# A change to a kernel

A Trainium2 kernel in raw Bass. Each change is traced through the code before it is run; then its result is given, and at the end why.

## The inputs

From the reference program:

~~~python
kernel_name = 'mk_seq_preln_d1_jaxref_r4_23cd35'
~~~

The reference program's inputs, by name, type and shape:

~~~text
L0_attn_u: float32 [16, 512, 256]
L0_attn_in_proj_w: float32 [1288, 256]
L0_attn_conv_w: float32 [768, 1, 4]
L0_attn_conv_b: float32 [768]
L0_attn_dt_bias: float32 [8]
L0_attn_A_log: float32 [3, 8]
L0_attn_D: float32 [8]
L0_attn_norm_w: float32 [512]
L0_attn_out_proj_w: float32 [256, 512]
L0_ffn_fast_b: float32 [16, 16]
L0_ffn_w_fc: float32 [1024, 256]
L0_ffn_w_proj: float32 [256, 1024]
L0_ffn_u: float32 [1024, 16]
L0_ffn_v: float32 [16, 256]
L0_ffn_gate: float32 []
~~~

## The kernel

This version passes the check below. Parts that the changes do not touch are left out, as marked.

~~~python
from contextlib import ExitStack
import numpy as np
import concourse.bass as bass
from concourse import mybir
ALU = mybir.AluOpType
ACT = mybir.ActivationFunctionType
F32 = mybir.dt.float32
F16 = mybir.dt.float16
BF16 = mybir.dt.bfloat16
I32 = mybir.dt.int32
AX_X = mybir.AxisListType.X
P = 128
DM = 256
KD = DM // P
T = 512
NC = T // P
DI = 512
NH, HD = 8, 64
# ... lines 19 to 28 left out
FLOOR = -104.0
ABOVE = -30000.0
HI, LO = 0, 1
# ... lines 32 to 34 left out
NDT = 25
# ... lines 36 to 40 left out
def build(nc, u, in_proj_w, conv_w, conv_b, dt_bias, A_log, D, norm_w, out_proj_w,
          fast_b, w_fc, w_proj, lr_u, lr_v, gate, out):
    S = u.shape[0]
    with ExitStack() as ctx:
# ... lines 45 to 51 left out
        ps_t = [bank("ps_t0"), bank("ps_t1")]
# ... lines 53 to 56 left out
        def half(b, n):
            return b[:, :].bitcast(F16)[:, 0:n]
# ... lines 59 to 67 left out
        NR = 3 * NC * NH
# ... lines 69 to 73 left out
        dtb = sb("dtb", [P, NH])
        alog = sb("alog", [P, 3, NH])
        aexp = sb("aexp", [P, 3, NH])
        a_neg = sb("a_neg", [P, NH])
# ... lines 78 to 80 left out
        u_in = sb("u_in", [P, 1])
# ... lines 82 to 99 left out
        xnT = sb("xnT", [P, 2, KD, T], F16)
        dtw = sb("dtw", [P, 9, NC, NH])
        dt_ = sb("dt_", [P, 2, NC, NH])
        ecs = sb("ecs", [P, 2, 2, NC, NH])
        ede = sb("ede", [P, 2, NC, NH])
        cp3 = sb("cp3", [P, NC, 3, NH], BF16)
        cT = sb("cT", [NR, 2, P], BF16)
        ncT = sb("ncT", [NR, 2, P], BF16)
# ... lines 108 to 111 left out
        Gm = sb("Gm", [P, NC, P])
        tok = sb("tok", [P, 6, DI])
# ... lines 114 to 127 left out
        ygT = sb("ygT", [P, 2, 2, DI // P, P], F16)
# ... lines 129 to 176 left out
        xT_ready, xhT_copied, xlT_copied = sem("xT_ready"), sem("xhT_copied"), sem("xlT_copied")
        dt_mm, dt_mm2, dt_step, dt_exp = sem("dt_mm"), sem("dt_mm2"), sem("dt_step"), sem("dt_exp")
        proj_done, acc_init, conv_step, xc_done, z_done = (
            sem("proj_done"), sem("acc_init"), sem("conv_step"), sem("xc_done"), sem("z_done"))
        bt_mm, bt_copied, g_mm, g_done = sem("bt_mm"), sem("bt_copied"), sem("g_mm"), sem("g_done")
        d_mm, l_done, m_done = sem("d_mm"), sem("l_done"), sem("m_done")
        xt_mm, xdt_done, xst_done = sem("xt_mm"), sem("xdt_done"), sem("xst_done")
        intra_mm, inter_mm, state_mm = sem("intra_mm"), sem("inter_mm"), sem("state_mm")
        ti_done, ti2_done, h_done, hd_done = sem("ti_done"), sem("ti2_done"), sem("h_done"), sem("hd_done")
        y_done, ssq_done, rv_step, yg_done, ygh_done, ygl_done = (
            sem("y_done"), sem("ssq_done"), sem("rv_step"), sem("yg_done"), sem("ygh_done"), sem("ygl_done"))
        yT_mm, yT_copied, o_mm, x2_done = sem("yT_mm"), sem("yT_copied"), sem("o_mm"), sem("x2_done")
        st2_done, mv2_done, rv2_step, xn2_done = sem("st2_done"), sem("mv2_done"), sem("rv2_step"), sem("xn2_done")
        x2h_done, x2l_done, x2T_mm, x2T_copied = sem("x2h_done"), sem("x2l_done"), sem("x2T_mm"), sem("x2T_copied")
# ... lines 191 to 211 left out
        def at(s, n, k):
            return s * n + (k + 1)
# ... lines 214 to 258 left out
        def _(pool):
# ... lines 260 to 298 left out
            def x_state(s, q, c):
                if c == 0:
                    pool.wait_ge(dt_exp, at(s, 3, 2))
                pool.wait_ge(xdt_done, at(s, 2 * NC, 2 * c))
                nc.gpsimd.tensor_tensor(
                    Xst[:, c % 2].rearrange("p (h d) -> p h d", h=NH), Xdt[:, c % 2].rearrange("p (h d) -> p h d", h=NH),
                    ede[:, q, c].unsqueeze(2).to_broadcast([P, NH, HD]), ALU.mult).then_inc(xst_done, 1)
            def decay_state(s, q, c):
                pool.wait_ge(h_done, at(s, NC - 1, c - 1))
                nc.gpsimd.tensor_tensor(
                    hd[:, :].rearrange("p (h d) -> p h d", h=NH), hst[:, (c - 1) % 2].rearrange("p (h d) -> p h d", h=NH),
                    ecs[:, q, 1, c].unsqueeze(2).to_broadcast([P, NH, HD]), ALU.mult).then_inc(hd_done, 1)
            def add_skip(s, c):
                pool.wait_ge(ti_done, at(s, NC - 1, c - 1))
                pool.wait_ge(xdt_done, at(s, 2 * NC, 2 * c + 1))
                nc.gpsimd.tensor_tensor(ti2[:, :], ti[:, :], XD[:, c % 2], ALU.add).then_inc(ti2_done, 1)
            def rms(s, c):
                pool.wait_ge(ssq_done, at(s, NC, c))
                nc.gpsimd.tensor_tensor(rv[:, 0, c:c + 1], ssq[:, c:c + 1], epsd[:, :], ALU.add).then_inc(rv_step, 1)
                pool.wait_ge(rv_step, at(s, 3 * NC, 3 * c))
                nc.gpsimd.tensor_tensor(rv[:, 1, c:c + 1], rv[:, 0, c:c + 1], mhalf[:, 0:1], ALU.pow).then_inc(rv_step, 1)
                pool.wait_ge(rv_step, at(s, 3 * NC, 3 * c + 1))
                nc.gpsimd.tensor_tensor(rv[:, 2, c:c + 1], rv[:, 1, c:c + 1], g_gate[:, :], ALU.mult).then_inc(rv_step, 1)
            def gate_low(s, c):
                pool.wait_ge(ygh_done, at(s, NC, c))
                nc.gpsimd.tensor_tensor(ygl[:, c % 2], yg[:, c % 2], ygh[:, c % 2], ALU.subtract).then_inc(ygl_done, 1)
            def stats2(s, c):
                pool.wait_ge(mv2_done, at(s, NC, c))
                nc.gpsimd.tensor_tensor(rv2[:, 0, c:c + 1], mv2[:, c, 1:2], epsb[:, 0:1], ALU.add).then_inc(rv2_step, 1)
# ... lines 328 to 331 left out
            def low2(s, c):
                pool.wait_ge(x2h_done, at(s, NC, c))
                nc.gpsimd.tensor_tensor(x2l[:, c % 2], xn2[:, c % 2], x2h[:, c % 2], ALU.subtract).then_inc(x2l_done, 1)
            def relu_low(s, j):
                pool.wait_ge(rh_done, at(s, NJ, j))
                nc.gpsimd.tensor_tensor(rT[:, LO, j], r2[:, j % 2], rT[:, HI, j], ALU.subtract).then_inc(rl_done, 1)
            def result(s, q, c):
                pool.wait_ge(ot_done, at(s, NC, c))
                if c >= 2:
                    pool.wait_ge(stored[c % 2], (s * (NC // 2) + c // 2) * 16)
                nc.gpsimd.tensor_tensor(ob[:, c % 2], ot[:, c % 2], x2[:, q, c], ALU.add).then_inc(ob_done, 1)
            def results_stored(s):
                for done in stored:
# ... lines 345 to 350 stand in the diff
                    relu_low(s - 1, 1)
                if nxt:
# ... lines 353 to 385 stand in the diff
                    relu_low(s, j)
                for c in range(NC):
                    result(s, q, c)
# ... lines 389 to 397 left out
        def _(act):
            n = [0]
            def step(ins):
                n[0] += 1
                ins.then_inc(prep_act, 1)
# ... lines 403 to 421 left out
            for g, (_, w, high, _, sc) in enumerate(groups):
# ... lines 423 to 425 left out
                else:
                    step(nc.scalar.activation(high, prep_banks[g % NB][:, 0:w], ACT.Copy, scale=sw[:, sc:sc + 1]))
            assert n[0] == ACT_GROUPS
            step(nc.scalar.activation(w_o[:, HI, :, :].rearrange("p a b -> p (a b)"),
                                      wo32.rearrange("p a b -> p (a b)"), ACT.Copy, scale=sw[:, 2:3]))
            assert n[0] == ACT_ALL
            def input_high(s):
# ... lines 433 to 442 stand in the diff
            def decays(s, q):
                act.wait_ge(dt_step, at(s, NDT, 18))
                nc.scalar.activation(ecs[:, q], ps_t[1][:, 0:2 * NC * NH].rearrange("p (a c h) -> p a c h", a=2, c=NC),
                                     ACT.Exp).then_inc(dt_exp, 1)
                nc.scalar.activation(ede[:, q], dtw[:, 6], ACT.Exp).then_inc(dt_exp, 1)
            def conv_init(s, k):
                m = CONV_ORDER[k]
                act.wait_ge(proj_done, at(s, len(PROJ), PROJ.index(("c", m))))
                if k >= 4:
                    act.wait_ge(xc_done, at(s, NM, k - 4))
                nc.scalar.activation(acc[:, k % 4], proj_banks[PROJ.index(("c", m)) % NPB][:, :], ACT.Identity,
                                     scale=cwu[:, m, 3:4], bias=cb[:, m:m + 1]).then_inc(acc_init, 1)
# ... lines 455 to 457 left out
            def gate_silu(s, c):
                act.wait_ge(proj_done, at(s, len(PROJ), PROJ.index(("z", c))))
                nc.scalar.activation(sz[:, c], proj_banks[PROJ.index(("z", c)) % NPB][:, :], ACT.Silu,
                                     scale=u_in[:, :]).then_inc(z_done, 1)
# ... lines 462 to 467 stand in the diff
                    k = 2 * c + g
                    if k >= 2:
                        act.wait_ge(m_done, at(s, 2 * NC, k - 2))
                nc.scalar.activation(Lb[:, g], d_banks[g][:, :], ACT.Exp).then_inc(l_done, 1)
            def state_copy(s):
                act.wait_ge(state_mm, at(s, NC - 1, 0))
                nc.scalar.activation(hst[:, 0], ps_i[:, :], ACT.Copy).then_inc(h_done, 1)
            def square(s, c):
                act.wait_ge(y_done, at(s, NC, c))
                nc.scalar.activation(ysq[:, :], yb[:, c % 2], ACT.Square, accum_out=ssq[:, c:c + 1]).then_inc(ssq_done, 1)
            def gate_high(s, c):
                act.wait_ge(yg_done, at(s, NC, c))
                nc.scalar.activation(ygh[:, c % 2], yg[:, c % 2], ACT.Copy).then_inc(ygh_done, 1)
            def high2(s, c):
                act.wait_ge(xn2_done, at(s, NC, c))
                nc.scalar.activation(x2h[:, c % 2], xn2[:, c % 2], ACT.Copy).then_inc(x2h_done, 1)
            def copy2(s, q, c):
                act.wait_ge(x2T_mm, at(s, NC, c))
                nc.scalar.activation(xn2T[:, q, :, :, c * P:(c + 1) * P],
                                     half(ps_t[1], 2 * KD * P).rearrange("p (a b t) -> p a b t", a=2, b=KD),
                                     ACT.Copy).then_inc(x2T_copied, 1)
            def relu(s, j):
                act.wait_ge(up_mm, at(s, NJ, j))
                nc.scalar.activation(r[:, j % 2], ps_f[:, :], ACT.Relu, scale=u_relu[:, :]).then_inc(r_done, 1)
            def relu_high(s, j):
                act.wait_ge(r2_done, at(s, NJ, j))
                nc.scalar.activation(rT[:, HI, j], r2[:, j % 2], ACT.Copy).then_inc(rh_done, 1)
# ... lines 495 to 503 stand in the diff
                conv_init(s, 4)
                gate_silu(s, 0)
                if ffn:
                    high2(s - 1, 3)
# ... lines 508 to 517 stand in the diff
                    relu_high(s - 1, 0)
# ... lines 519 to 570 stand in the diff
                for j in range(NJ):
                    relu(s, j)
# ... lines 573 to 579 stand in the diff
            with act.Fori(0, S // 2 - 1) as i:
                round_(i * 2 + 1, 1)
                round_(i * 2 + 2, 0)
            round_(S - 1, 1, nxt=False)
            finish(S - 1, 1)
        @block.vector
        def _(dve):
            n = [0]
            def step(ins):
                n[0] += 1
                ins.then_inc(prep_dve, 1)
# ... lines 591 to 678 left out
            def input_norm(s, q):
                dve.wait_ge(rs1_step, at(s, 3, 2))
                if type(s) is not int or s:
                    dve.wait_ge(xl_done, at(s - 1, 1, 0))
# ... lines 683 to 734 stand in the diff
                        m = CONV_ORDER[k + a]
                        if d == 1:
                            dve.wait_ge(acc_init, at(s, NM, k + a))
                        else:
                            dve.wait_ge(conv_step, at(s, 3 * NM, 3 * k + 2 * (d - 2) + a))
# ... lines 740 to 748 stand in the diff
                dve.wait_ge(l_done, at(s, 2 * NC, 2 * c + g))
                if c >= 2:
                    dve.wait_ge(intra_mm, at(s, NC, c - 2))
                V.tensor_tensor(Mb[:, 2 * (c % 2) + g], Lb[:, g].rearrange("p (h t) -> p h t", h=4),
                                Gm[:, c].unsqueeze(1).to_broadcast([P, 4, P]), ALU.mult).then_inc(m_done, 1)
            def x_tokens(s, q, c):
# ... lines 755 to 759 left out
                V.tensor_tensor(Xdt[:, c % 2].rearrange("p (h d) -> p h d", h=NH), xt,
                                dt_[:, q, c].unsqueeze(2).to_broadcast([P, NH, HD]), ALU.mult).then_inc(xdt_done, 1)
                V.tensor_tensor(XD[:, c % 2].rearrange("p (h d) -> p h d", h=NH), xt,
                                d_bc[:, :].unsqueeze(2).to_broadcast([P, NH, HD]), ALU.mult).then_inc(xdt_done, 1)
            def from_state(s, q, c):
                dve.wait_ge(inter_mm, at(s, NC - 1, c - 1))
                V.tensor_tensor(ti[:, :].rearrange("p (h d) -> p h d", h=NH), ps_i[:, :].rearrange("p (h d) -> p h d", h=NH),
                                ecs[:, q, 0, c].unsqueeze(2).to_broadcast([P, NH, HD]), ALU.mult).then_inc(ti_done, 1)
            def y_sum(s, c):
                dve.wait_ge(intra_mm, at(s, NC, c))
                if c:
                    dve.wait_ge(ti2_done, at(s, NC - 1, c - 1))
                V.tensor_tensor(yb[:, c % 2], ps_y[:, :], ti2[:, :] if c else XD[:, 0], ALU.add).then_inc(y_done, 1)
            def next_state(s, c):
                dve.wait_ge(state_mm, at(s, NC - 1, c))
                dve.wait_ge(hd_done, at(s, NC - 2, c - 1))
                V.tensor_tensor(hst[:, c % 2], ps_i[:, :], hd[:, :], ALU.add).then_inc(h_done, 1)
            def gated(s, c):
                dve.wait_ge(rv_step, at(s, 3 * NC, 3 * c + 2))
                if c == 0:
# ... lines 780 to 794 stand in the diff
            def norm2(s, q, c):
                dve.wait_ge(rv2_step, at(s, 3 * NC, 3 * c + 2))
                V.tensor_scalar(xn2[:, c % 2], x2[:, q, c], mv2[:, c, 0:1], rv2[:, 2, c:c + 1],
                                ALU.subtract, ALU.mult).then_inc(xn2_done, 1)
            def relu_square(s, j):
                dve.wait_ge(r_done, at(s, NJ, j))
                if j >= 2:
                    dve.wait_ge(rl_done, at(s, NJ, j - 2))
                V.tensor_tensor(r2[:, j % 2], r[:, j % 2], r[:, j % 2], ALU.mult).then_inc(r2_done, 1)
            def down_scale(s, c):
                dve.wait_ge(dn_mm, at(s, NC, c))
                if c >= 2:
                    dve.wait_ge(ob_done, at(s, NC, c - 2))
# ... lines 808 to 818 stand in the diff
                conv(s, 4)
                if ffn:
                    relu_square(s - 1, 0)
                    relu_square(s - 1, 1)
                if nxt:
                    input_stats(s + 1, p)
                if ffn:
                    relu_square(s - 1, 2)
                if nxt:
# ... lines 828 to 880 stand in the diff
                for c in range(NC):
# ... lines 882 to 892 stand in the diff
                round_(i * 2 + 2, 0)
            round_(S - 1, 1, nxt=False)
            finish(S - 1, 1)
        @block.tensor
        def _(pe):
            n = [0]
            def step(ins):
                n[0] += 1
                ins.then_inc(prep_pe, 1)
# ... lines 902 to 930 left out
            for g, (src, _, _, _, _) in enumerate(groups):
# ... lines 932 to 936 left out
                for k, a in enumerate(src):
                    rows = a.shape[0]
# ... lines 939 to 942 left out
            def input_transpose(s, part):
# ... lines 944 to 955 left out
            def dt_product(s):
                pe.wait_ge(xhT_copied, at(s, 1, 0))
                pe.wait_ge(xlT_copied, at(s, 1, 0))
# ... lines 959 to 962 left out
                i.then_inc(dt_mm, 1)
            def cumulate(s):
                pe.wait_ge(dt_step, at(s, NDT, 16))
                a = dtw[:, 8].rearrange("p c h -> p (c h)")
                mm(ps_t[1][:, 0:NC * NH], tri[:, :], a, start=True, stop=True)
                mm(ps_t[1][:, NC * NH:2 * NC * NH], ones[:, :], a, start=True, stop=True).then_inc(dt_mm2, 1)
            def cum_rows(s):
                pe.wait_ge(dt_step, at(s, NDT, 22))
                tr(ps_t[0][:, :].bitcast(BF16)[0:NR, 0:P], cp3[:, :, :, :].rearrange("p a b c -> p (a b c)"),
                   identb[:, :]).then_inc(dt_mm2, 1)
            def project(s, k):
                kind, m = PROJ[k]
                if k >= NPB:
# ... lines 976 to 978 left out
                    else:
# ... lines 980 to 986 stand in the diff
                        pe.wait_ge(ti_done, at(s - 1, NC - 1, NC - 2))
                    else:
                        pe.wait_ge(l_done, at(s - 1, 2 * NC, 2 * NC - 1))
                if kind == "c":
                    i = three(proj_banks[k % NPB][:, :], lambda wp, xp, kk: w_in[:, wp, kk, DI + m * P:DI + (m + 1) * P],
# ... lines 992 to 1002 left out
            def g_product(s):
# ... lines 1004 to 1007 left out
                i.then_inc(g_mm, 1)
            def decay_logs(s, q, c, g):
                if c == 0:
                    pe.wait_ge(dt_step, at(s, NDT, 24))
# ... lines 1012 to 1015 left out
                rows = pick[:, c * NH + 4 * g:c * NH + 4 * g + 4, :]
                for h in range(4):
# ... lines 1018 to 1031 stand in the diff
                    i = tr(ps_t[0][:, m * P:(m + 1) * P], xc[:, m, c * P:(c + 1) * P], ident[:, :])
                i.then_inc(xt_mm, 1)
            def intra(s, c):
                pe.wait_ge(m_done, at(s, 2 * NC, 2 * c + 1))
                pe.wait_ge(xdt_done, at(s, 2 * NC, 2 * c))
# ... lines 1037 to 1047 left out
            def state(s, c):
# ... lines 1049 to 1054 left out
            def gate_transpose(s, c):
# ... lines 1056 to 1062 left out
            def out_product(s, c):
                pe.wait_ge(yT_copied, at(s, NC, c))
                three(ps_t[0][:, 0:DM], lambda wp, xp, k: ygT[:, c % 2, xp, k, :],
                      lambda wp, xp, k: w_o[:, wp, k, :], DI // P).then_inc(o_mm, 1)
# ... lines 1067 to 1074 left out
            def up(s, q, j):
                if j == 0:
                    pe.wait_ge(x2T_copied, at(s, NC, NC - 1))
                else:
                    pe.wait_ge(r_done, at(s, NJ, j - 1))
                three(ps_f[:, :], lambda wp, xp, k: w_up[:, wp, k, j * P:(j + 1) * P],
                      lambda wp, xp, k: xn2T[:, q, xp, k, :], KD).then_inc(up_mm, 1)
            def down(s, c):
# ... lines 1083 to 1088 left out
                for part in (HI, LO):
                    for j in range(NJ):
                        i = mm(down_banks[c % 2][:, 0:DM], rT[:, part, j, c * P:(c + 1) * P], w_dn[:, j, :],
                               start=(part == HI and j == 0), stop=(part == LO and j == NJ - 1))
# ... lines 1093 to 1116 stand in the diff
                project(s, 8)
                if ffn:
                    up(s - 1, p, 1)
                project(s, 9)
                if ffn:
                    up(s - 1, p, 2)
                if ffn:
                    pe.wait_ge(x2_done, at(s - 1, NC, 3))
                else:
# ... lines 1126 to 1206 stand in the diff
                for c in range(NC):
                    down(s, c)
            input_transpose(0, HI)
            pe.wait_ge(xhT_copied, 1)
            input_transpose(0, LO)
# ... lines 1212 to 1239 left out
~~~

## The check

Each version is built for the chip and then run in the instruction-level simulator with its race detector on. The run must end, and the outputs must be finite and agree with the reference within bounds. A version can fail by a data race, a semaphore race, a deadlock, NaN or inf, wrong values, a read of memory that it has not written, or a refusal by the build. The simulator fills memory that was never written with NaN and refuses most reads of bytes that still belong to an earlier tile. The race detector takes semaphore waits and drains, with what follows from them, as order. Queue order serves between TensorE's matmuls and transposes, except in the row-tile case below; on another engine it does not order a compute instruction's write after an earlier compute instruction's read, whatever the distance. It also counts as data races, when nothing orders them, two engines on one PSUM bank and 32-partition quadrant, reads included; two matmuls from different row tiles of one tiling mode into one bank and quadrant; and two Pool instructions in which different Q7 cores both read or both write the same 16 partitions, the cores being counted from each operand's start partition. A wait on an engine's compute instruction covers its earlier compute instructions. Most reads of SBUF or PSUM bytes last written under another tensor's name are refused, padding included.

## Change 1, to the kernel above

~~~diff
--- before.py
+++ after.py
@@ -345,6 +345,7 @@
                     pool.wait_ge(done, (s + 1) * (NC // 2) * 16)
             def round_(s, q, ffn=True, nxt=True):
                 if ffn:
+                    low2(s - 1, 2)
                     stats2(s - 1, 3)
                     low2(s - 1, 3)
                     relu_low(s - 1, 0)
@@ -353,33 +354,37 @@
                     input_stats(s + 1)
                 if ffn:
                     relu_low(s - 1, 2)
-                    relu_low(s - 1, 3)
                 if nxt:
                     input_low(s + 1)
-                if ffn:
+                x_state(s, q, 0)
+                if ffn:
+                    relu_low(s - 1, 3)
                     relu_low(s - 1, 4)
-                    relu_low(s - 1, 5)
-                x_state(s, q, 0)
-                if ffn:
-                    relu_low(s - 1, 6)
-                    relu_low(s - 1, 7)
                 for c in range(NC):
+                    if c == 1 or c == 2:
+                        decay_state(s, q, c)
                     if c:
                         add_skip(s, c)
-                    if c == 1 or c == 2:
-                        decay_state(s, q, c)
+                    if c >= 2:
+                        low2(s, c - 2)
+                    if c == 0 and ffn:
+                        relu_low(s - 1, 5)
+                    rms(s, c)
                     if c < NC - 2:
                         x_state(s, q, c + 1)
-                    rms(s, c)
+                    if c == 0 and ffn:
+                        relu_low(s - 1, 6)
+                        relu_low(s - 1, 7)
+                    if c and ffn:
+                        result(s - 1, 1 - q, c - 1)
+                    gate_low(s, c)
                     if c:
                         stats2(s, c - 1)
-                        low2(s, c - 1)
-                    if ffn:
-                        result(s - 1, 1 - q, c)
-                    gate_low(s, c)
-                if ffn:
+                if ffn:
+                    result(s - 1, 1 - q, 3)
                     results_stored(s - 1)
             def finish(s, q):
+                low2(s, 2)
                 stats2(s, 3)
                 low2(s, 3)
                 for j in range(NJ):
@@ -433,10 +438,10 @@
                 act.wait_ge(xn_done, at(s, NC, NC - 1))
                 nc.scalar.activation(xh[:, :, :].rearrange("p a b -> p (a b)"),
                                      xn[:, :, :].rearrange("p a b -> p (a b)"), ACT.Copy).then_inc(xh_done, 1)
-            def input_copy(s):
-                act.wait_ge(xT_ready, at(s, 2, HI))
-                nc.scalar.activation(xnT[:, HI].rearrange("p a b -> p (a b)"), half(ps_t[1], KD * T),
-                                     ACT.Copy).then_inc(xhT_copied, 1)
+            def input_copy(s, part):
+                act.wait_ge(xT_ready, at(s, 2, part))
+                nc.scalar.activation(xnT[:, part].rearrange("p a b -> p (a b)"), half(ps_t[1], KD * T),
+                                     ACT.Copy).then_inc(xhT_copied if part == HI else xlT_copied, 1)
             def dt_exp_abs(s):
                 act.wait_ge(dt_step, at(s, NDT, 1))
                 nc.scalar.activation(dtw[:, 2], dtw[:, 1], ACT.Exp, scale=-1.0).then_inc(dt_exp, 1)
@@ -462,6 +467,13 @@
             def b_copy(s):
                 act.wait_ge(bt_mm, at(s, 1, 0))
                 nc.scalar.activation(Bt[:, :, :].rearrange("p a b -> p (a b)"), ps_t[0][:, :], ACT.Copy).then_inc(bt_copied, 1)
+            def g_copy(s):
+                act.wait_ge(g_mm, at(s, 1, 0))
+                nc.scalar.activation(Gm[:, :, :].rearrange("p c t -> p (c t)"), ps_t[1][:, :], ACT.Copy).then_inc(g_done, 1)
+            def gate_copy(s, c):
+                act.wait_ge(yT_mm, at(s, NC, c))
+                nc.scalar.activation(ygT[:, c % 2].rearrange("p a b t -> p (a b t)"), half(ps_t[1], 2 * DI),
+                                     ACT.Copy).then_inc(yT_copied, 1)
             def decay_matrix(s, c, g):
                 act.wait_ge(d_mm, at(s, 2 * NC, 2 * c + g))
                 if c or g:
@@ -495,9 +507,13 @@
             def round_(s, q, ffn=True, nxt=True):
                 conv_init(s, 0)
                 if ffn:
+                    gate_copy(s - 1, 3)
+                conv_init(s, 1)
+                if ffn:
+                    high2(s - 1, 2)
+                conv_init(s, 2)
+                if ffn:
                     copy2(s - 1, 1 - q, 2)
-                conv_init(s, 1)
-                conv_init(s, 2)
                 conv_init(s, 3)
                 conv_silu(s, 0)
                 conv_silu(s, 1)
@@ -508,10 +524,9 @@
                 conv_init(s, 5)
                 conv_silu(s, 2)
                 conv_silu(s, 3)
+                gate_silu(s, 1)
                 if ffn:
                     copy2(s - 1, 1 - q, 3)
-                gate_silu(s, 1)
-                if ffn:
                     relu(s - 1, 0)
                 gate_silu(s, 2)
                 if ffn:
@@ -519,52 +534,59 @@
                     relu(s - 1, 1)
                 conv_silu(s, 4)
                 conv_silu(s, 5)
+                gate_silu(s, 3)
                 if ffn:
                     relu_high(s - 1, 1)
                     relu(s - 1, 2)
-                gate_silu(s, 3)
+                b_copy(s)
+                g_copy(s)
+                if nxt:
+                    input_high(s + 1)
                 if ffn:
                     relu_high(s - 1, 2)
                     relu(s - 1, 3)
-                b_copy(s)
+                decay_matrix(s, 0, 0)
                 if ffn:
                     relu_high(s - 1, 3)
+                decay_matrix(s, 0, 1)
+                if ffn:
                     relu(s - 1, 4)
-                decay_matrix(s, 0, 0)
-                if ffn:
                     relu_high(s - 1, 4)
-                    relu(s - 1, 5)
-                decay_matrix(s, 0, 1)
-                if nxt:
-                    input_high(s + 1)
-                if ffn:
-                    relu_high(s - 1, 5)
-                    relu(s - 1, 6)
                 for c in range(NC):
-                    if c == 1 and nxt:
-                        input_copy(s + 1)
+                    if c >= 2:
+                        high2(s, c - 2)
+                    if c < NC - 1:
+                        decay_matrix(s, c + 1, 0)
+                    if c == 2 and nxt:
+                        dt_exp_abs(s + 1)
+                    if c == 0 and ffn:
+                        relu(s - 1, 5)
+                    square(s, c)
+                    if c < NC - 1:
+                        decay_matrix(s, c + 1, 1)
+                    if c:
+                        gate_copy(s, c - 1)
+                    else:
+                        if ffn:
+                            relu_high(s - 1, 5)
+                        if nxt:
+                            input_copy(s + 1, HI)
+                        state_copy(s)
+                        if ffn:
+                            relu(s - 1, 6)
+                            relu_high(s - 1, 6)
+                            relu(s - 1, 7)
+                            relu_high(s - 1, 7)
+                        if nxt:
+                            input_copy(s + 1, LO)
+                    gate_high(s, c)
                     if c == 3 and nxt:
                         decays(s + 1, 1 - q)
-                    if c < NC - 1:
-                        decay_matrix(s, c + 1, 0)
-                    if c == 0 and ffn:
-                        relu_high(s - 1, 6)
-                        relu(s - 1, 7)
-                    if c < NC - 1:
-                        decay_matrix(s, c + 1, 1)
-                    if c == 0 and ffn:
-                        relu_high(s - 1, 7)
-                    if c == 0:
-                        state_copy(s)
-                    square(s, c)
-                    if c:
-                        high2(s, c - 1)
-                    if c > 1:
+                    if c >= 2:
                         copy2(s, q, c - 2)
-                    if c == 2 and nxt:
-                        dt_exp_abs(s + 1)
-                    gate_high(s, c)
             def finish(s, q):
+                gate_copy(s, 3)
+                high2(s, 2)
                 copy2(s, q, 2)
                 high2(s, 3)
                 copy2(s, q, 3)
@@ -573,7 +595,8 @@
                     relu_high(s, j)
             act.wait_ge(prep_dve, DVE_ALL)
             input_high(0)
-            input_copy(0)
+            input_copy(0, HI)
+            input_copy(0, LO)
             dt_exp_abs(0)
             decays(0, 0)
             round_(0, 0, ffn=False)
@@ -683,52 +706,70 @@
                 for c in range(NC):
                     V.tensor_scalar(xn[:, c], x_sb[:, q, c], mv1[:, c, 0:1], rs1s[:, c:c + 1],
                                     ALU.subtract, ALU.mult).then_inc(xn_done, 1)
-            def input_copy(s):
-                dve.wait_ge(xT_ready, at(s, 2, LO))
-                V.tensor_copy(xnT[:, LO].rearrange("p a b -> p (a b)"), half(ps_t[1], KD * T)).then_inc(xlT_copied, 1)
-            def dt_link(s, k, ins):
-                ins.then_inc(dt_step, 1)
-                dve.wait_ge(dt_step, at(s, NDT, k))
             DX, AXX, EX, RX, S1, Q1, DE, PL, A1 = range(9)
             def w(k):
                 return dtw[:, k]
             def heads(t):
                 return t[:, :].unsqueeze(1).to_broadcast([P, NC, NH])
-            def dt_start(s):
-                dve.wait_ge(dt_mm, at(s, 1, 0))
-                dt_link(s, 0, V.scalar_tensor_tensor(
-                    w(DX), ps_t[0][:, 0:NC * NH].rearrange("p (c h) -> p c h", c=NC), u_in[:, :], heads(dtb),
-                    ALU.mult, ALU.add))
-                dt_link(s, 1, V.scalar_tensor_tensor(w(AXX), w(DX), -1.0, w(DX), ALU.mult, ALU.max))
-            def dt_softplus(s, q):
-                dt_link(s, 2, V.tensor_scalar(w(RX), w(DX), 0.0, None, ALU.max))
-                dve.wait_ge(dt_exp, at(s, 3, 0))
-                dt_link(s, 3, V.tensor_scalar(w(S1), w(EX), 2.0, None, ALU.add))
-                dt_link(s, 4, V.reciprocal(w(Q1), w(S1)))
-                dt_link(s, 5, V.tensor_tensor(w(S1), w(EX), w(Q1), ALU.mult))
-                dt_link(s, 6, V.tensor_tensor(w(Q1), w(S1), w(S1), ALU.mult))
-                dt_link(s, 7, V.tensor_scalar(w(PL), w(Q1), 1.0 / 13, None, ALU.mult))
-                for k, d in enumerate((11, 9, 7, 5, 3)):
-                    dt_link(s, 8 + k, V.scalar_tensor_tensor(w(PL), w(PL), 1.0 / d, w(Q1), ALU.add, ALU.mult))
-                dt_link(s, 13, V.scalar_tensor_tensor(w(PL), w(PL), 1.0, w(S1), ALU.add, ALU.mult))
-                dt_link(s, 14, V.scalar_tensor_tensor(dt_[:, q], w(PL), 2.0, w(RX), ALU.mult, ALU.add))
-                dt_link(s, 15, V.tensor_tensor(w(A1), dt_[:, q], heads(a_neg), ALU.mult))
-                dt_link(s, 16, V.tensor_scalar(w(A1), w(A1), FLOOR, None, ALU.max))
-            def dt_decays(s):
+            def dt_steps(s, q, k0, k1):
+                raw = ps_t[0][:, 0:NC * NH].rearrange("p (c h) -> p c h", c=NC)
                 cum = ps_t[1][:, 0:NC * NH].rearrange("p (c h) -> p c h", c=NC)
                 tot = ps_t[1][:, NC * NH:2 * NC * NH].rearrange("p (c h) -> p c h", c=NC)
-                dve.wait_ge(dt_mm2, at(s, 2, 0))
-                dt_link(s, 17, V.tensor_copy(w(PL), cum))
-                dt_link(s, 18, V.tensor_tensor(w(DE), tot, w(PL), ALU.subtract))
-                dt_link(s, 19, V.tensor_copy(cp3[:, :, 0, :], w(PL)))
-                dt_link(s, 20, V.tensor_tensor(w(RX), w(PL), cp3[:, :, 0, :], ALU.subtract))
-                dt_link(s, 21, V.tensor_copy(cp3[:, :, 1, :], w(RX)))
-                dt_link(s, 22, V.tensor_tensor(cp3[:, :, 2, :], w(RX), cp3[:, :, 1, :], ALU.subtract))
-            def dt_rows(s, q):
-                dve.wait_ge(dt_mm2, at(s, 2, 1))
                 rows = ps_t[0][:, :].bitcast(BF16)[0:NR, 0:P]
-                dt_link(s, 23, V.tensor_copy(cT[:, q], rows))
-                dt_link(s, 24, V.tensor_scalar(ncT[:, q], rows, -1.0, None, ALU.mult))
+                for k in range(k0, k1):
+                    if k == 0:
+                        dve.wait_ge(dt_mm, at(s, 1, 0))
+                    elif k == 17:
+                        dve.wait_ge(dt_mm2, at(s, 2, 0))
+                    elif k == 23:
+                        dve.wait_ge(dt_mm2, at(s, 2, 1))
+                    else:
+                        if k == 3:
+                            dve.wait_ge(dt_exp, at(s, 3, 0))
+                        dve.wait_ge(dt_step, at(s, NDT, k - 1))
+                    if k == 0:
+                        i = V.scalar_tensor_tensor(w(DX), raw, u_in[:, :], heads(dtb), ALU.mult, ALU.add)
+                    elif k == 1:
+                        i = V.scalar_tensor_tensor(w(AXX), w(DX), -1.0, w(DX), ALU.mult, ALU.max)
+                    elif k == 2:
+                        i = V.tensor_scalar(w(RX), w(DX), 0.0, None, ALU.max)
+                    elif k == 3:
+                        i = V.tensor_scalar(w(S1), w(EX), 2.0, None, ALU.add)
+                    elif k == 4:
+                        i = V.reciprocal(w(Q1), w(S1))
+                    elif k == 5:
+                        i = V.tensor_tensor(w(S1), w(EX), w(Q1), ALU.mult)
+                    elif k == 6:
+                        i = V.tensor_tensor(w(Q1), w(S1), w(S1), ALU.mult)
+                    elif k == 7:
+                        i = V.tensor_scalar(w(PL), w(Q1), 1.0 / 13, None, ALU.mult)
+                    elif k < 13:
+                        i = V.scalar_tensor_tensor(w(PL), w(PL), 1.0 / (11, 9, 7, 5, 3)[k - 8], w(Q1), ALU.add, ALU.mult)
+                    elif k == 13:
+                        i = V.scalar_tensor_tensor(w(PL), w(PL), 1.0, w(S1), ALU.add, ALU.mult)
+                    elif k == 14:
+                        i = V.scalar_tensor_tensor(dt_[:, q], w(PL), 2.0, w(RX), ALU.mult, ALU.add)
+                    elif k == 15:
+                        i = V.tensor_tensor(w(A1), dt_[:, q], heads(a_neg), ALU.mult)
+                    elif k == 16:
+                        i = V.tensor_scalar(w(A1), w(A1), FLOOR, None, ALU.max)
+                    elif k == 17:
+                        i = V.tensor_copy(w(PL), cum)
+                    elif k == 18:
+                        i = V.tensor_tensor(w(DE), tot, w(PL), ALU.subtract)
+                    elif k == 19:
+                        i = V.tensor_copy(cp3[:, :, 0, :], w(PL))
+                    elif k == 20:
+                        i = V.tensor_tensor(w(RX), w(PL), cp3[:, :, 0, :], ALU.subtract)
+                    elif k == 21:
+                        i = V.tensor_copy(cp3[:, :, 1, :], w(RX))
+                    elif k == 22:
+                        i = V.tensor_tensor(cp3[:, :, 2, :], w(RX), cp3[:, :, 1, :], ALU.subtract)
+                    elif k == 23:
+                        i = V.tensor_copy(cT[:, q], rows)
+                    else:
+                        i = V.tensor_scalar(ncT[:, q], rows, -1.0, None, ALU.mult)
+                    i.then_inc(dt_step, 1)
             def conv(s, k):
                 for d in (1, 2, 3):
                     for a in (0, 1):
@@ -740,9 +781,6 @@
                         V.scalar_tensor_tensor(
                             acc[:, (k + a) % 4, d:T], proj_banks[PROJ.index(("c", m)) % NPB][:, 0:T - d],
                             cwu[:, m, 3 - d:4 - d], acc[:, (k + a) % 4, d:T], ALU.mult, ALU.add).then_inc(conv_step, 1)
-            def g_copy(s):
-                dve.wait_ge(g_mm, at(s, 1, 0))
-                V.tensor_copy(Gm[:, :, :].rearrange("p c t -> p (c t)"), ps_t[1][:, :]).then_inc(g_done, 1)
             def weigh(s, c, g):
                 if c == 0 and g == 0:
                     dve.wait_ge(g_done, at(s, 1, 0))
@@ -780,15 +818,14 @@
                     dve.wait_ge(z_done, at(s, NC, NC - 1))
                 V.scalar_tensor_tensor(yg[:, c % 2], yb[:, c % 2], rv[:, 2, c:c + 1], sz[:, c], ALU.mult,
                                        ALU.mult).then_inc(yg_done, 1)
-            def gate_copy(s, c):
-                dve.wait_ge(yT_mm, at(s, NC, c))
-                V.tensor_copy(ygT[:, c % 2].rearrange("p a b t -> p (a b t)"), half(ps_t[1], 2 * DI)).then_inc(yT_copied, 1)
             def residual(s, q, c):
                 dve.wait_ge(o_mm, at(s, NC, c))
                 V.scalar_tensor_tensor(x2[:, q, c], ps_t[0][:, 0:DM], u_out[:, :], x_sb[:, q, c], ALU.mult,
                                        ALU.add).then_inc(x2_done, 1)
+            def moments(s, q, c):
                 dve.wait_ge(x2_done, at(s, NC, c))
                 V.bn_stats(st2[:, c], x2[:, q, c]).then_inc(st2_done, 1)
+            def moments_sum(s, q, c):
                 dve.wait_ge(st2_done, at(s, NC, c))
                 V.memset(pause[:, :], 0.0)
                 V.bn_aggr(mv2[:, c], st2[:, c]).then_inc(mv2_done, 1)
@@ -808,11 +845,14 @@
                 V.tensor_tensor(ot[:, c % 2], down_banks[c % 2][:, 0:DM], dn_bc[:, :], ALU.mult).then_inc(ot_done, 1)
             def round_(s, q, ffn=True, nxt=True):
                 p = 1 - q
-                if ffn:
-                    gate_copy(s - 1, 3)
+                dt_steps(s, q, 23, 25)
+                if ffn:
+                    norm2(s - 1, p, 2)
                 conv(s, 0)
                 if ffn:
                     residual(s - 1, p, 3)
+                    moments(s - 1, p, 3)
+                    moments_sum(s - 1, p, 3)
                 conv(s, 2)
                 if ffn:
                     norm2(s - 1, p, 3)
@@ -828,53 +868,80 @@
                     input_norm(s + 1, p)
                 if ffn:
                     relu_square(s - 1, 3)
-                g_copy(s)
-                if ffn:
-                    relu_square(s - 1, 4)
                 weigh(s, 0, 0)
-                if ffn:
-                    relu_square(s - 1, 5)
                 weigh(s, 0, 1)
                 x_tokens(s, q, 0)
                 if ffn:
-                    relu_square(s - 1, 6)
+                    relu_square(s - 1, 4)
+                dt = (lambda k0, k1: dt_steps(s + 1, p, k0, k1)) if nxt else (lambda k0, k1: None)
                 for c in range(NC):
+                    if c:
+                        from_state(s, q, c)
+                    if c == 2:
+                        dt(0, 2)
+                    if c == 3:
+                        dt(12, 13)
+                    if c >= 2:
+                        norm2(s, q, c - 2)
+                    if c == 3:
+                        dt(13, 14)
+                    y_sum(s, c)
+                    if c == 2:
+                        dt(2, 3)
+                    if c == 3:
+                        dt(14, 17)
                     if c < NC - 1:
                         weigh(s, c + 1, 0)
-                    if c == 0 and ffn:
-                        relu_square(s - 1, 7)
-                    if c < NC - 1:
+                        if c == 2:
+                            dt(3, 4)
+                        if c == 0 and ffn:
+                            relu_square(s - 1, 5)
                         weigh(s, c + 1, 1)
-                    if c:
-                        from_state(s, q, c)
-                    if c == 3 and nxt:
-                        dt_decays(s + 1)
+                        if c == 2:
+                            dt(4, 5)
+                    if c == 1 or c == 2:
+                        next_state(s, c)
+                    if c == 2:
+                        dt(5, 6)
                     if c < NC - 1:
                         x_tokens(s, q, c + 1)
-                    y_sum(s, c)
+                    if c == 2:
+                        dt(6, 7)
+                    if c == 0 and ffn:
+                        relu_square(s - 1, 6)
+                        relu_square(s - 1, 7)
+                    gated(s, c)
+                    if c == 2:
+                        dt(7, 8)
                     if c:
-                        gate_copy(s, c - 1)
-                    if c == 1 or c == 2:
-                        next_state(s, c)
-                    if ffn:
-                        down_scale(s - 1, c)
-                    if c:
+                        if ffn:
+                            down_scale(s - 1, c - 1)
+                        if c == 2:
+                            dt(8, 9)
+                        if c == 3:
+                            dt(17, 19)
                         residual(s, q, c - 1)
-                    gated(s, c)
-                    if nxt:
-                        if c == 1:
-                            input_copy(s + 1)
                         if c == 2:
-                            dt_start(s + 1)
-                    if c:
-                        norm2(s, q, c - 1)
-                    if c == 2 and nxt:
-                        dt_softplus(s + 1, p)
-                if nxt:
-                    dt_rows(s + 1, p)
+                            dt(9, 10)
+                        if c == 3:
+                            dt(19, 20)
+                        moments(s, q, c - 1)
+                        if c == 2:
+                            dt(10, 11)
+                        if c == 3:
+                            dt(20, 21)
+                        moments_sum(s, q, c - 1)
+                        if c == 2:
+                            dt(11, 12)
+                        if c == 3:
+                            dt(21, 23)
+                if ffn:
+                    down_scale(s - 1, 3)
             def finish(s, q):
-                gate_copy(s, 3)
+                norm2(s, q, 2)
                 residual(s, q, 3)
+                moments(s, q, 3)
+                moments_sum(s, q, 3)
                 norm2(s, q, 3)
                 for j in range(NJ):
                     relu_square(s, j)
@@ -882,11 +949,7 @@
                     down_scale(s, c)
             input_stats(0, 0)
             input_norm(0, 0)
-            input_copy(0)
-            dt_start(0)
-            dt_softplus(0, 0)
-            dt_decays(0)
-            dt_rows(0, 0)
+            dt_steps(0, 0, 0, 23)
             round_(0, 0, ffn=False)
             with dve.Fori(0, S // 2 - 1) as i:
                 round_(i * 2 + 1, 1)
@@ -980,7 +1043,7 @@
                         pe.wait_ge(z_done, at(s, NC, m2))
                 elif type(s) is not int or s:
                     if k == 1:
-                        pe.wait_ge(x2_done, at(s - 1, NC, 2))
+                        pe.wait_ge(dt_step, at(s, NDT, 24))
                     elif k == 2:
                         pe.wait_ge(y_done, at(s - 1, NC, NC - 1))
                     elif k == 3:
@@ -1018,14 +1081,14 @@
                     mm(d_banks[g][:, h * P:(h + 1) * P], pick[:, c * NH + 4 * g + h, :], cT[:, q], start=(h == 0), stop=False)
                 mm(d_banks[g][:, :], identb[:, :], above[:, :, :].rearrange("p h t -> p (h t)"), start=False, stop=False)
                 mm(d_banks[g][:, :], ncT[:, q], rows.rearrange("k h p -> k (h p)"), start=False, stop=True).then_inc(d_mm, 1)
-            def x_transpose(s, c):
+            def x_transpose(s, c, nxt=True):
                 if c == 0:
                     pe.wait_ge(bt_copied, at(s, 1, 0))
                     pe.wait_ge(xc_done, at(s, NM, NM - 1))
-                elif c == 1:
-                    pe.wait_ge(xdt_done, at(s, 2 * NC, 1))
-                elif c == 2:
-                    pe.wait_ge(xdt_done, at(s, 2 * NC, 3))
+                elif c < 3:
+                    pe.wait_ge(xdt_done, at(s, 2 * NC, 2 * c - 1))
+                elif nxt:
+                    pe.wait_ge(dt_step, at(s + 1, NDT, 0))
                 else:
                     pe.wait_ge(x2_done, at(s, NC, 0))
                 for m in range(DI // P):
@@ -1093,24 +1156,25 @@
                 i.then_inc(dn_mm, 1)
             def round_(s, q, ffn=True, nxt=True):
                 p = 1 - q
+                project(s, 0)
                 if ffn:
                     pe.wait_ge(x2T_copied, at(s - 1, NC, 1))
+                    gate_transpose(s - 1, 3)
+                project(s, 1)
+                if ffn:
+                    pe.wait_ge(yT_copied, at(s - 1, NC, 3))
                     transpose2(s - 1, 2)
-                project(s, 0)
-                project(s, 1)
-                if ffn:
-                    pe.wait_ge(x2T_copied, at(s - 1, NC, 2))
-                    gate_transpose(s - 1, 3)
                 project(s, 2)
-                project(s, 3)
                 if ffn:
                     pe.wait_ge(dt_step, at(s, NDT, 24))
                     out_product(s - 1, 3)
+                project(s, 3)
                 project(s, 4)
                 project(s, 5)
-                if ffn:
+                project(s, 6)
+                if ffn:
+                    pe.wait_ge(x2T_copied, at(s - 1, NC, 2))
                     transpose2(s - 1, 3)
-                project(s, 6)
                 project(s, 7)
                 if ffn:
                     up(s - 1, p, 0)
@@ -1126,81 +1190,85 @@
                     pe.wait_ge(dt_step, at(s, NDT, 24))
                 b_transpose(s)
                 if ffn:
-                    up(s - 1, p, 3)
                     pe.wait_ge(x2T_copied, at(s - 1, NC, 3))
                 g_product(s)
                 if ffn:
-                    up(s - 1, p, 4)
+                    up(s - 1, p, 3)
                 decay_logs(s, q, 0, 0)
-                if ffn:
-                    up(s - 1, p, 5)
                 decay_logs(s, q, 0, 1)
                 x_transpose(s, 0)
                 if ffn:
-                    up(s - 1, p, 6)
+                    up(s - 1, p, 4)
                 for c in range(NC):
-                    if c < NC - 1:
-                        decay_logs(s, q, c + 1, 0)
-                    if c == 0 and ffn:
-                        up(s - 1, p, 7)
                     if c:
                         inter(s, c)
                     intra(s, c)
                     if c < NC - 1:
+                        decay_logs(s, q, c + 1, 0)
+                        if c == 0 and ffn:
+                            up(s - 1, p, 5)
                         decay_logs(s, q, c + 1, 1)
-                        x_transpose(s, c + 1)
-                    if c < NC - 1:
-                        state(s, c)
-                    if c == 0:
+                    if c == 0 and nxt:
+                        pe.wait_ge(g_done, at(s, 1, 0))
+                        input_transpose(s + 1, HI)
+                    elif c == 1:
                         if nxt:
-                            pe.wait_ge(g_done, at(s, 1, 0))
-                            input_transpose(s + 1, HI)
-                    if c == 1:
-                        if nxt:
-                            pe.wait_ge(xhT_copied, at(s + 1, 1, 0))
+                            pe.wait_ge(xlT_copied, at(s + 1, 1, 0))
                         else:
                             pe.wait_ge(g_done, at(s, 1, 0))
                         gate_transpose(s, 0)
-                    if c == 2:
+                    elif c == 2:
+                        pe.wait_ge(yT_copied, at(s, NC, 0))
+                        gate_transpose(s, 1)
+                    elif c == 3:
+                        pe.wait_ge(x2T_copied, at(s, NC, 0))
+                        gate_transpose(s, 2)
+                    if c < NC - 1:
+                        state(s, c)
+                        x_transpose(s, c + 1, nxt)
+                    if c == 0:
+                        if ffn:
+                            up(s - 1, p, 6)
+                            up(s - 1, p, 7)
                         if nxt:
-                            pe.wait_ge(xlT_copied, at(s + 1, 1, 0))
-                        gate_transpose(s, 1)
-                    if c == 3:
-                        pe.wait_ge(x2T_copied, at(s, NC, 0))
-                        if nxt:
+                            pe.wait_ge(xhT_copied, at(s + 1, 1, 0))
+                            input_transpose(s + 1, LO)
+                    else:
+                        if ffn:
+                            down(s - 1, c - 1)
+                        if c == 3 and nxt:
+                            pe.wait_ge(yT_copied, at(s, NC, 2))
                             cumulate(s + 1)
-                            pe.wait_ge(dt_exp, at(s + 1, 3, 1))
-                        gate_transpose(s, 2)
-                    if ffn:
-                        down(s - 1, c)
-                    if c:
-                        if c < NC - 1:
-                            pe.wait_ge(xdt_done, at(s, 2 * NC, 2 * (c + 1) + 1))
-                        elif nxt:
-                            pe.wait_ge(dt_step, at(s + 1, NDT, 0))
+                        if c < 3:
+                            pe.wait_ge(xdt_done, at(s, 2 * NC, 2 * c + 3))
                         else:
                             pe.wait_ge(x2_done, at(s, NC, 1))
                         out_product(s, c - 1)
-                    if c == 1 and nxt:
-                        pe.wait_ge(yT_copied, at(s, NC, 0))
-                        input_transpose(s + 1, LO)
-                    if c == 2:
-                        if nxt:
-                            pe.wait_ge(x2_done, at(s, NC, 1))
+                        if c == 1 and nxt:
+                            pe.wait_ge(x2_done, at(s, NC, 0))
                             dt_product(s + 1)
-                    if c > 1:
-                        pe.wait_ge(yT_copied, at(s, NC, c - 1))
-                        transpose2(s, c - 2)
+                        if c == 2:
+                            pe.wait_ge(yT_copied, at(s, NC, 1))
+                            transpose2(s, 0)
+                        if c == 3:
+                            if nxt:
+                                pe.wait_ge(dt_exp, at(s + 1, 3, 1))
+                            else:
+                                pe.wait_ge(yT_copied, at(s, NC, 2))
+                            transpose2(s, 1)
+                if ffn:
+                    down(s - 1, 3)
                 if nxt:
                     pe.wait_ge(x2_done, at(s, NC, 2))
                     cum_rows(s + 1)
             def finish(s, q):
                 pe.wait_ge(x2T_copied, at(s, NC, 1))
+                gate_transpose(s, 3)
+                pe.wait_ge(yT_copied, at(s, NC, 3))
                 transpose2(s, 2)
-                pe.wait_ge(x2T_copied, at(s, NC, 2))
-                gate_transpose(s, 3)
                 pe.wait_ge(x2_done, at(s, NC, 2))
                 out_product(s, 3)
+                pe.wait_ge(x2T_copied, at(s, NC, 2))
                 transpose2(s, 3)
                 for j in range(NJ):
                     up(s, q, j)
~~~

### Trace

1. Hunks in order.
- Pool: `low2(s-1,2)` moves into the next round, `result` trails by one chunk, and `x_state` and `decay_state` are reordered.
- ACT: `input_copy` takes both parts, and `g_copy` and `gate_copy` arrive from DVE. `high2` now trails by two chunks and the round is reordered. The semaphores touched are xhT_copied, xlT_copied, g_done and yT_copied.
- DVE: the dt chain becomes `dt_steps(k0,k1)`, spread over c=2 and c=3, with steps 23 and 24 in the next round. `residual` is split into three, and `down_scale` trails by one.
- PE: `project(s,1)` waits on dt_step 24. `x_transpose(3)` gets new waits, and the orders on ps_t[0] and ps_t[1] change.

2. Does ps_t[1] ever get overwritten before its reader ends? PE order in a middle round:
- g_product, wait g_done, HI, wait xhT_copied, LO, wait xlT_copied, gate_transpose(0).
- Wait yT_copied(0), gate_transpose(1), wait yT_copied(1), transpose2(0), wait x2T_copied(0), gate_transpose(2).
- Wait yT_copied(2), cumulate, wait dt_exp 1, transpose2(1).
- Next round: x2T_copied(1), gate_transpose(3), yT_copied(3), transpose2(2), x2T_copied(2), transpose2(3), x2T_copied(3), g_product.

Cumulate has two readers. DVE reads at steps 17 and 18, and `decays` waits for step 18 before its own read, so dt_exp 1 covers both. Every link closes.

3. ps_t[0] in the same round:
- b_transpose, bt_copied, x_transpose(0), xdt 1, x_transpose(1), xdt 3, x_transpose(2).
- xdt 5, out_product(0), x2_done(0), dt_product, dt_step 0, x_transpose(3).
- xdt 7 (2*2+3), out_product(1), x2_done(1), out_product(2), x2_done(2), cum_rows.
- dt_step 24, out_product(3), x2_done(3), b_transpose.

With nxt=False, x_transpose(3) waits x2_done(0) instead. It is closed too.

4. Why may `project(s,1)` drop x2_done(s-1,2)? Formerly `down_scale(s-2,3)` came before residual(s-1,2) on DVE; now it is the last instruction of the DVE round. The new wait is dt_step 24 of s, issued at the next round's start after that down_scale. A wait on an engine's compute instruction covers its earlier compute instructions, so a down-bank reader is covered. Steps 23 and 24 need only cum_rows, which PE issued at the end of the previous round, so no cycle forms.

5. Does the dt chain keep its links? Steps wait on k-1 except 0, 17 and 23. Step 17 waits dt_mm2, and cumulate waits step 16. Step 23 waits the second dt_mm2, and cum_rows waits step 22. Step 3 waits both dt_exp and step 2. The ranges are 0-2, 2-3, 3-4, up to 11-12 at c=2, then 12-13, 13-14, 14-17, 17-19, 19-20, 20-21, 21-23 and 23-25. That gives 25 increments, matching NDT. The prologue gives 0-23 and round 0 gives 23-25.

6. Could c=0 stall? PE issues intra(0), decay_logs(1,0), up(5), decay_logs(1,1), HI, state(0), x_transpose(1), up(6), up(7), LO. ACT runs decay(1,0), relu 5, square 0, decay(1,1), relu_high 5, HI copy, state_copy, relu 6 and 7, LO copy, gate_high 0. DVE runs y_sum 0, weigh(1,0), square 5, weigh(1,1), x_tokens 1, squares 6 and 7, gated 0. Pool runs relu_low 5, rms 0, x_state 1, relu_low 6 and 7, gate_low 0. Each wait points to an earlier item on its producer's queue. relu_square(7) needs relu_low(5), which precedes rms.

7. Trip c=2. dt 0 needs dt_product, at the end of PE's c=1. norm2(0) needs stats2(0), the last of Pool's c=1, fed by moments_sum(0). weigh(3,0) needs decay(3,0), issued before dt_exp_abs. dt 3 needs dt_exp_abs, which needs only step 1. state(2) needs x_state(2) from Pool's c=1. It moves on.

8. Trip c=3. gated(3) needs rms(3), which follows low2(1), high2(1), norm2(1) and stats2(1). down_scale(2) needs down(2), issued before cumulate. decays follows gate_high(3), and step 18 follows down_scale(2). residual(2) needs out_product(2). down(3) is before cum_rows. No cycle appears.

9. Does the round head deadlock on ACT? `copy2(3)` now follows gate_silu(1), while up(0), after project 7, waits x2T_copied(3). This needs z1 at index 7 or less, and PROJ is left out. There are ten projections. The old copy2(3) already followed conv_init(5) and gate_silu(0), so all six c entries and z0 are at most 7. Slots 8 and 9 therefore hold two of z1 to z3. Ascending z order puts z1 at 7 or less, so it closes on that order.

10. Buffers whose owners moved.
- Gm: ACT g_copy(s) waits g_mm, behind x2T_copied(s-1,3), which follows norm2(s-1,3) on DVE, after all weighs of s-1.
- ygT[c%2]: gate_copy(2) waits yT_mm(2), issued after out_product(0); gate_copy(3) comes after out_product(1).
- ygh[c%2]: gate_high(2) follows gate_copy(0), and gate_high(3) follows gate_copy(1). gate_low inherits this through ygh_done.
- xn2[0]: norm2(2) waits rv2 of chunk 2, and Pool's stats2(2) comes after low2(0) and low2(1).
- x2h[0]: high2(2) follows copy2(0); high2(3) follows copy2(1) and (2).
- x2l follows x2h_done in the same way.

11. r[j%2]: relu(j) waits only up_mm, so ACT must have seen relu_square(j-2). In the new order relu_high(j-1) always comes before relu(j), which closes it. XD[0]: x_tokens(2) writes after y_sum(0) read it on DVE, where queue order would not serve. gated(0) has waited rv_step, fed by y_done(0), so it is closed. The hd, ti and ti2 reuses close on h_done(1), ti2_done(c-1) and rms(c-1).

12. Xdt reuse at c=1: x_tokens(2) overwrites Xdt[0], read by Pool's x_state(0). from_state(1) has waited inter(1), which follows state_copy and state(0), whose data comes from x_state(0). x_tokens(3) has the same cover through next_state(1).

13. Edges. Input copies moved engine, but xlT_copied, g_done and yT_copied each have only ACT increments. ACT may read PSUM and write SBUF f16. In `finish`, norm2(2), high2(2), low2(2) and transpose2(2) all appear, and gate_transpose(3) waits x2T_copied(1). With nxt=False, transpose2(1) waits yT_copied(2). `dt` is a no-op there, and gate_transpose(0) waits g_done.

14. input_high(s+1) now sits before relu 3. It needs input_norm, which needs Pool's input_stats after relu_low(1), and relu_square(2), fed by relu 2. Both precede it. relu_low(3) now follows x_state(0), and relu_square(5) is its first dependant, after x_tokens(0).

15. Nothing printed fails. The riskiest new access is project(s,1) writing a bank that the trailing down_scale may still read; `pe.wait_ge(dt_step, at(s, NDT, 24))` closes it. The residual doubt lies in the unseen waits in x_tokens, down, intra and PROJ. The forecast is a pass.

Verdict before the run: it passes the check (chance of passing: 85 in 100).

### Result

The version failed with a data race.

~~~text
RaceCondition: Single-core race (core 0)
READ(tok) without proper synchronization with prior op WRITE(tok) which is DVE instruction #162, but this READ is only synchronized with DVE instructions through #161.
Prior Instruction I-2104 : DVE TensorTensor out=[dt.float32@tok_set+1024:[[3072, 128], [1, 512]]] in=[dt.float32@ps_t0_set:[[512, 128], [1, 512]], dt.float32@d_bc_set:[[8, 128], [1, 8], [0, 64]]] op=AluOpType.mult  update:S[xdt_done]++1
Current Instruction I-2106 : DVE TensorTensor wait:S[intra_mm]>=1 out=[dt.float32@yb_set:[[1024, 128], [1, 512]]] in=[dt.float32@ps_y_set:[[512, 128], [1, 512]], dt.float32@tok_set+1024:[[3072, 128], [1, 512]]] op=AluOpType.add  update:S[y_done]++1
~~~

## Trying a fix

The read of `tok` is `y_sum(s, 0)`, which takes `XD[:, 0]`. The prior write, DVE #162 (I-2104), is the second instruction of `x_tokens(s, q, 0)`. `y_sum` waits on `intra_mm` >= 1; `intra` has waited `xdt_done` at `2 * c`, a count of 1, which is only the `Xdt` write, #161. Before the change, two `weigh` calls and `x_tokens(s, q, 1)` stood between, and `x_transpose(s, 1)` waited `xdt_done` at index 1. The new DVE order puts `y_sum(s, c)` ahead of them; with no `ffn` it directly follows `x_tokens`. A repair can make this read wait for count 2 of `xdt_done`. A wait in `y_sum` for chunk 0 does so and keeps the order. Later chunks read `ti2` behind `ti2_done`, so they need nothing; the split `moments` and `dt_steps` keep their waits.

~~~diff
--- before.py
+++ after.py
@@ -808,4 +808,6 @@
                 if c:
                     dve.wait_ge(ti2_done, at(s, NC - 1, c - 1))
+                else:
+                    dve.wait_ge(xdt_done, at(s, 2 * NC, 1))
                 V.tensor_tensor(yb[:, c % 2], ps_y[:, :], ti2[:, :] if c else XD[:, 0], ALU.add).then_inc(y_done, 1)
             def next_state(s, c):
~~~

`at(s, 2 * NC, 1)` is the count that the XD write itself brings, so the read is ordered after it. That write stands earlier on the DVE queue, so the wait cannot deadlock, and later `xdt_done` increments come behind it on the same queue. No count changes. The remaining risk is a second fault hidden by this early stop, in the moved waits around left-out lines of `x_tokens`, `down`, `intra` or `PROJ`. The printed reuses all close on recounting, so a pass is likely. Chance of passing: 82 in 100.

The patched version passed the check.

The run confirms that the wait cures the fault; the patched version was not run on a chip. It adds no order beyond the needed one and gives up no part of the change. The cause's "`dt_steps` keep their waits" is too wide: steps 17 and 23 now wait only `dt_mm2`, and their links to steps 16 and 22 come through `cumulate` and `cum_rows`. No other printed place needs this mend.

## Why change 1 failed

The deciding rule comes from the message and the check: DVE program order alone gives no read-after-write order, so either an explicit drain must stand between the two, or the reader must have waited, directly or through another engine, for the increment of the write that it reads or of a later compute instruction on that engine.

Before the change, the `xt_mm` of chunk 1 likely carried that order to DVE, through the wait in `x_transpose(s, 1)`; the wait of `x_tokens` on it is left out.

The Trainium skill's VectorE page measured stale tails between consecutive DVE ops without a semaphore. Here a PE product intervenes, which may hide the hazard in time. No chip run shows which holds.

The trace in hindsight. Step 11 is true as far as it goes, but it stopped short. It took up "XD[0]: x_tokens(2) writes after y_sum(0) read it" and closed only that write-after-read. The read-after-write from `x_tokens(0)` to `y_sum(0)` was never tested.

Step 6 listed "y_sum 0, weigh(1,0), square 5, weigh(1,1), x_tokens 1" but asked only about stalls. It did not ask what the move of `x_tokens 1` behind `y_sum 0` removed.

The printed code sufficed: `intra` shows `2 * c`, and the second of the two `xdt_done` increments in `x_tokens` belongs to `XD`.

Step 9 also rested on an assumed ascending z order in `PROJ`, which is not printed. Step 15 is false in "Nothing printed fails" and in its forecast of a pass. It placed the remaining doubt in unseen waits, while the fault lay between printed lines.

To carry over. When a reorder moves a consumer ahead of another instruction on its own engine, recount which semaphore value its remaining waits imply. Unless an explicit drain stands between, those waits must cover the last same-engine write it reads, through that write's increment or that of a later compute instruction on the engine. For `XD` the write's own increment is the second of two on `xdt_done`, and a count of 1 falls short of it.
